# A change to a kernel

A Trainium2 kernel in raw Bass. Each change is traced through the code before it is run; then its result is given, and at the end why.

## The inputs

From the reference program:

~~~python
kernel_name = 'mk_early_fusion_d1_tok_img512_r4_a5b0e1'
~~~

The reference program's inputs, by name, type and shape:

~~~text
x: float32 [8, 32, 32, 29]
txt: float32 [8, 512, 128]
L0_tok_W: float32 [29, 128]
L0_attn_gamma: float32 [128]
L0_attn_beta: float32 [128]
L0_attn_Wq: float32 [128, 128]
L0_attn_bq: float32 [128]
L0_attn_Wk: float32 [128, 128]
L0_attn_bk: float32 [128]
L0_attn_Wv: float32 [128, 128]
L0_attn_bv: float32 [128]
L0_attn_Wpos: float32 [128, 128]
L0_attn_u_bias: float32 [8, 16]
L0_attn_v_bias: float32 [8, 16]
L0_attn_Wo: float32 [128, 128]
L0_attn_bo: float32 [128]
L0_ffn_Wr: float32 [128, 8]
L0_ffn_br: float32 [8]
L0_ffn_W1: float32 [8, 128, 512]
L0_ffn_W2: float32 [8, 128, 512]
L0_ffn_W3: float32 [8, 512, 128]
~~~

## The kernel

This version passes the check below. Parts that the changes do not touch are left out, as marked.

~~~python
from contextlib import ExitStack
import numpy as np
import concourse.bass as bass
from concourse import mybir
F32 = mybir.dt.float32
F16 = mybir.dt.float16
I32 = mybir.dt.int32
U32 = mybir.dt.uint32
ACT = mybir.ActivationFunctionType
ALU = mybir.AluOpType
AX = mybir.AxisListType
ds = bass.ds
P = 128
B = 8
S_IMG, S_TXT = 1024, 512
S = S_IMG + S_TXT
D = 128
NH, DH = 8, 16
# ... lines 19 to 22 left out
CH = 512
NT = S // P
NC = S // CH
TC = CH // P
NG = B * NT
# ... lines 28 to 30 left out
PART = 3 * DH
# ... lines 32 to 39 left out
VW = 2 * DH
DW = P + 1
class Chain:
# ... lines 43 to 49 left out
    def settle_apart(self):
        self.settle()
        self.eng.sem_inc(self.sem, 1)
# ... lines 53 to 57 left out
        def sb(name, shape, dt=F32):
            return c.enter_context(nc.sbuf_tensor(name, shape, dt))
# ... lines 60 to 125 left out
def embed_block(nc, ctx, io, g):
# ... lines 127 to 132 left out
    g.pick = kept("pick", [P, 2, 2, VW])
    g.s_tables = ctx.enter_context(nc.semaphore("tables"))
    with ExitStack() as c:
        def sb(name, shape, dt=F32):
            return c.enter_context(nc.sbuf_tensor(name, shape, dt))
        def bank(name):
            return c.enter_context(nc.psum_tensor(name, [P, CH], F32))
# ... lines 140 to 145 left out
        xt = sb("xt", [F_IN, 2, CH])
        h = sb("h", [P, NT, D])
        z = sb("z", [P, NT, D])
        z2 = [sb(f"z2_{p}", [P, NT, D]) for p in range(2)]
        st = sb("st", [P, NT, 6])
        mv = sb("mv", [P, NT, 2])
        std = sb("std", [P, NT])
        rstd = sb("rstd", [P, NT])
        var = sb("var", [P, NT])
# ... lines 155 to 157 left out
        vals = [sb(f"vals{p}", [P, NH, NT, VW]) for p in range(2)]
# ... lines 159 to 167 left out
        links = 2 * (2 * NT + 3)
# ... lines 169 to 175 left out
        with nc.Block() as block:
            @block.sync
            def _(sp):
# ... lines 179 to 205 left out
                for p in range(2):
                    sp.sem_inc(s_out[p], 16 * 7)
# ... lines 208 to 211 left out
            def _(pool):
# ... lines 213 to 218 left out
                def turn(b, p, nth, ahead, here):
                    for k in range(NC if here else 0):
                        cols = slice(k * CH, (k + 1) * CH)
# ... lines 222 to 228 left out
            def _(pe):
                pe.wait_ge(s_const, 48)
                def turn(b, p, nth, ahead, here):
# ... lines 232 to 246 left out
                    if here:
                        pe.wait_ge(s_z, b + 1)
                        for k in range(NC):
# ... lines 250 to 254 left out
                            pe.matmul(b_q[:, :], g.wt[:, 0, :], xn[:, k * CH:(k + 1) * CH], start=True, stop=True)
                            pe.matmul(b_k[:, :], g.wt[:, 1, :], xn[:, k * CH:(k + 1) * CH],
# ... lines 257 to 259 left out
                            for t in range(TC):
                                ins = pe.matmul(b_v[k][:, t * P:(t + 1) * P], xn[:, k * CH + t * P:k * CH + (t + 1) * P],
# ... lines 262 to 265 left out
            def _(act):
                act.sem_inc(s_full, 1)
                def turn(b, p, nth, ahead, here):
                    def root(n):
                        act.wait_ge(s_var, 2 * b + n + 3)
                        act.activation(std[:, :], var[:, :], ACT.Sqrt).then_inc(s_std, 1)
                    if ahead and not here:
                        root(0)
                        root(1)
                    if here:
                        for k in range(NC):
                            if ahead and k == NC - 1:
                                root(1)
                            cols = slice(k * CH, (k + 1) * CH)
                            act.wait_ge(s_zt, NC * b + k + 1)
                            act.activation(xn[:, cols], b_z[:, :], ACT.Identity, bias=g.beta[:, 0:1],
                                           scale=g.gamma[:, 0:1]).then_inc(s_xn, 1)
                            if ahead and k == 0:
                                root(0)
                            act.wait_ge(s_qk, NC * b + k + 1)
                            act.wait_ge(s_lo, NC * b + k + 1)
                            if k == 0:
                                act.wait_ge(s_out[p], 16 * 7 * (nth + 1))
                            for dst in (full, hi[p]):
                                act.activation(dst[:, 0, cols], b_q[:, :], ACT.Identity, bias=g.bqs[:, 0:1],
                                               scale=QSCALE)
                                ins = act.activation(dst[:, 1, cols], b_k[:, :], ACT.Identity, bias=g.bk[:, 0:1])
                            ins.then_inc(s_full, 1)
                all_turns(act, turn)
            @block.vector
            def _(dve):
                dve.sem_inc(s_vs, 1)
                dve.sem_inc(s_lo, NC)
                for p in range(2):
                    dve.memset(vals[p][:, :, :, :], 1.0)
                dve.wait_ge(s_const, 48)
                def turn(b, p, nth, ahead, here):
                    ch = Chain(dve, s_chain, links * (b + 1))
                    def parts(k):
                        dve.wait_ge(s_v, NC * b + k + 1)
                        if k == 0:
                            dve.wait_ge(s_out[p], 16 * 7 * (nth + 1))
                        dve.tensor_tensor(
                            vals[p][:, :, TC * k:TC * (k + 1), 0:DH],
                            b_v[k][:, :].rearrange("p (t h d) -> p h t d", t=TC, h=NH),
                            bvb[:, :].rearrange("p (h d) -> p h d", h=NH).unsqueeze(2).to_broadcast([P, NH, TC, DH]),
                            ALU.add).then_inc(s_vs, 1)
                    if not ahead:
                        for k in range(NC):
                            parts(k)
                        return
                    dve.wait_ge(s_x, 32 * (b + 2))
                    for q in range(2):
                        dve.wait_ge(s_xt, 2 * b + q + 3)
                        dve.tensor_copy(xt[:, q, :], b_xt[0:F_IN, :]).then_inc(s_xts, 1)
                        dve.wait_ge(s_emb, 2 * b + q + 3)
                        dve.tensor_tensor(h[:, TC * q:TC * (q + 1), :], b_emb[:, :].rearrange("p (t d) -> p t d", t=TC),
                                          pe_tok[:, TC * q:TC * (q + 1), :], ALU.add).then_inc(s_hpart, 1)
                    dve.wait_ge(s_hpart, 2 * b + 4)
                    dve.sem_inc(s_h0, 1)
                    for n, (src, dst) in enumerate(((h, z), (z, z2[1 - p]))):
                        for t in range(NT):
                            ch.add(dve.bn_stats(st[:, t, :], src[:, t, :]))
                        ch.settle_apart()
                        for t in range(NT):
                            ins = dve.bn_aggr(mv[:, t, :], st[:, t, :])
                            if t == NT - 1:
                                ch.add(ins)
                        ch.settle()
                        dve.tensor_scalar(var[:, :], mv[:, :, 1], EPS, None, ALU.add).then_inc(s_var, 1)
                        dve.wait_ge(s_std, 2 * b + n + 3)
                        ch.add(dve.reciprocal(rstd[:, :], std[:, :]))
                        ch.settle()
                        for t in range(NT):
                            ch.add(dve.tensor_scalar(dst[:, t, :], src[:, t, :], mv[:, t, 0:1], rstd[:, t:t + 1],
                                                     ALU.subtract, ALU.mult))
                        ch.settle()
                        dve.sem_inc(s_z if n else s_hread, 1)
                        if here:
                            parts(n)
                    if here:
                        parts(NC - 1)
                    assert ch.n == links
# ... lines 349 to 355 stand in the diff
        for _ in range(min(count, NT * NC - m)):
            steps.append(("PRE", m))
            m += 1
# ... lines 359 to 376 stand in the diff
LINKS_PREP = 2 * 4
def attend_block(nc, ctx, io, g):
    with ExitStack() as c:
        def sb(name, shape, dt=F32):
            return c.enter_context(nc.sbuf_tensor(name, shape, dt))
        def bank(name):
            return c.enter_context(nc.psum_tensor(name, [P, CH], F32))
        def sem(name):
            return ctx.enter_context(nc.semaphore("at_" + name))
        def pair(name, shape, dt=F32):
            return [sb(f"{name}{p}", shape, dt) for p in range(2)]
        tabs, rot, mask1, mask2, pick = g.tabs, g.rot, g.mask1, g.mask2, g.pick
        k3, q3 = pair("k3", [P, S], F16), pair("q3", [P, S], F16)
        vo, wp3 = pair("vo", [P, NT * VW]), pair("wp3", [PART, 2 * D], F16)
        ah, al = pair("ah", [P, S + 4], F16), pair("al", [P, S + 4], F16)
# ... lines 392 to 398 stand in the diff
        score = [bank(f"score{i}") for i in range(3)]
        pre = [bank(f"pre{i}") for i in range(2)]
        shared = [bank(f"shared{i}") for i in range(2)]
        o_bank = bank("o_bank")
        s_clear, s_ahead = sem("cleared"), sem("unit_ahead")
        s_load = [sem("loaded0"), sem("loaded1")]
        s_score, s_exp, s_pv, s_evac = sem("score"), sem("exp"), sem("pv"), sem("evac")
        s_pre, s_max, s_shared, s_sread = sem("pre"), sem("max"), sem("shared"), sem("shared_read")
        s_a, s_dg = sem("a_ready"), sem("diag_ready")
        s_nm, s_guard, s_blank = sem("nm"), sem("guard"), sem("blank_rows")
        s_cxout, s_cxfree, s_apart = sem("cx_stored"), sem("cx_free"), sem("apart")
        s_sums, s_copied, s_cx, s_vchain, s_af, s_ah, s_dt, s_hi = (sem(n) for n in ("sums", "context_copied", "context", "vector_chain", "turned", "turned_hi", "diag", "diag_hi"))
        order = unit_order()
        def scores(pe, n, p, u):
            k, t = n // NT, n % NT
            lo, hi = k * CH, (k + 1) * CH
            out = score[n % 3]
            pe.wait_ge(s_exp, u * STEPS + n + 1)
            keys = slice(t * P, (t + 1) * P)
            first = True
            a, b = max(lo, min(hi, t * P - 1)), max(lo, min(hi, t * P + P - 1))
            if lo < a:
                for tab, w in ((2, ah), (2, al), (3, ah)):
                    pe.matmul(out[:, 0:a - lo], tabs[:, tab, keys], w[p][:, lo + 2:a + 2], start=first, stop=False)
                    first = False
            if a < b:
                x = a - (t * P - 1)
                for w in (dgh, dgl):
                    pe.matmul(out[:, a - lo:b - lo], g.ident16[:, :], w[p][:, t, x:x + b - a], start=first,
                              stop=False)
                    first = False
            if b < hi:
                for tab, w in ((0, ah), (0, al), (1, ah)):
                    pe.matmul(out[:, b - lo:CH], tabs[:, tab, keys], w[p][:, b + 1:hi + 1], start=first, stop=False)
                    first = False
            if n == 0:
                pe.wait_ge(s_guard, 16 * (u + 1))
# ... lines 436 to 450 stand in the diff
            pe.matmul(shared[0][:, :], wp3[p][:, 0:D], q3[p][0:PART, cols], start=True, stop=True)
            pe.matmul(shared[1][:, :], wp3[p][:, D:2 * D], q3[p][0:PART, cols], start=True,
                      stop=True).then_inc(s_shared, 1)
        def diagonal(pe, j, p, use):
            pe.wait_ge(s_sread, use + 1)
            for side in range(2):
                for i in range(3):
                    t = 3 * j + i
                    keys = slice(t * P, (t + 1) * P)
                    for n, (tab, w) in enumerate(((2 * side, ah), (2 * side, al), (2 * side + 1, ah))):
                        ins = pe.matmul(shared[side][:, i * DW:(i + 1) * DW], tabs[:, tab, keys],
                                        w[p][:, t * P + side:t * P + side + DW], start=(n == 0), stop=(n == 2))
            ins.then_inc(s_shared, 1)
        def premax(pe, m, p, v):
            t, k = m // NC, m % NC
            lo, hi = k * CH, (k + 1) * CH
            out = pre[m % 2]
            rows = slice(t * P, (t + 1) * P)
            pe.wait_ge(s_max, v * STEPS + m + 1)
            pieces = []
            a, b = max(lo, min(hi, t * P)), max(lo, min(hi, t * P + P))
            if lo < a:
                pieces.append((lo, a, ah[p][:, t * P + 1:t * P + P + 1], tabs[:, 0, lo:a], P))
            if a < b:
                pieces.append((a, b, dgh[p][:, t, 1:DW], g.ident16[:, :], P))
            if b < hi:
                if b == t * P + P:
                    pieces.append((b, b + 1, ah[p][:, t * P + 2:t * P + P + 1], tabs[:, 2, b:b + 1], P - 1))
                    b += 1
                pieces.append((b, hi, ah[p][:, t * P + 2:t * P + P + 2], tabs[:, 2, b:hi], P))
            pe.matmul(out[:, :], q3[p][0:PART, rows], k3[p][0:PART, lo:hi], start=True, stop=False)
            for i, (x, y, w, r, rows_out) in enumerate(pieces):
                ins = pe.matmul(out[0:rows_out, x - lo:y - lo], w, r, start=False, stop=(i == len(pieces) - 1))
            ins.then_inc(s_pre, 1)
        def turns(eng, body, batch_end):
            with eng.Fori(0, B) as b:
                with eng.Fori(0, NH // HEADS) as hp:
                    for n in range(HEADS):
                        p, head = n % 2, hp * HEADS + n
                        u = b * NH + head
                        body(p=p, u=u, q=1 - p, v=u + 1, loads=b * (NH // 2) + hp * (HEADS // 2) + n // 2 + 1 + p,
                             use=b * SHARED_B + hp * (HEADS * SHARED) + SHARED * (n + 1), head=head,
                             links=b * (NH * LINKS_PREP) + hp * (HEADS * LINKS_PREP) + LINKS_PREP * (n + 1))
                batch_end(b)
        with nc.Block() as block:
            @block.sync
            def _(sp):
                def load(q, v, head):
                    sp.dma_start(k3[q][0:PART, :], io.QK[ds(v, 1), 1].rearrange("o r s -> (o r) s")).then_inc(s_load[q], 16)
                    sp.dma_start(q3[q][0:PART, :], io.QK[ds(v, 1), 0].rearrange("o r s -> (o r) s")).then_inc(s_load[q], 16)
                    sp.dma_start(wp3[q][:, :], io.WP3[ds(head, 1)].rearrange("o r s -> (o r) s")).then_inc(s_load[q], 16)
                    sp.dma_start(vo[q][:, :], io.VS[ds(v, 1)].rearrange("o r s -> (o r) s")).then_inc(s_load[q], 16)
                def guard(q, use):
                    sp.wait_ge(s_sread, use + SHARED + 1)
                    sp.dma_start(q3[q][PART:PART + 1, :], nmh[:, :]).then_inc(s_guard, 16)
                blank_rows = io.XS.rearrange("(u a r) d -> u a (r d)", u=UNITS, a=16)
                sp.wait_ge(s_clear, 2)
                load(0, 0, 0)
                sp.dma_start(io.QK[UNITS], io.QK[0]).then_inc(s_ahead, 16)
                sp.dma_start(io.VS[UNITS], io.VS[0]).then_inc(s_ahead, 16)
# ... lines 511 to 517 stand in the diff
                                 io.blank[p].rearrange("(a r) d -> a (r d)", a=16)).then_inc(s_blank, 16)
                turns(sp, body, lambda b: sp.wait_ge(s_ahead, 32))
                sp.wait_ge(s_guard, 16 * (UNITS + 1))
# ... lines 521 to 527 stand in the diff
                        scores(pe, n, p, u)
                    elif kind == "PV":
                        values(pe, n, p, u)
                    elif kind == "R":
                        if n == 0:
                            pe.wait_ge(s_load[q], loads * 64)
                        turned(pe, n, q, use + n)
                    elif kind == "X":
                        if n < NC:
                            pe.wait_ge(s_a, v * NC + n + 1)
                        diagonal(pe, n, q, use + 3 + n)
                    elif kind == "PRE":
                        if n % 9 == 0:
                            pe.wait_ge(s_dg, v * 4 + n // 9 + 1)
                        premax(pe, n, q, v)
                    elif kind == "GUARD":
                        pe.wait_ge(s_nm, v + 1)
                        pe.wait_ge(s_sread, use + 8)
                        pe.transpose(shared[0][0:NT, 0:P], nm[:, :], g.ident[:, :]).then_inc(s_shared, 1)
                for kind, n in PREPARE:
                    step(kind, n, None, None, 0, 0, 1, 0)
                def body(p, u, q, v, loads, use, head, links):
                    for kind, n in order:
                        step(kind, n, p, u, q, v, loads, use)
                def batch_end(b):
                    pe.wait_ge(s_evac, (b + 1) * (NH * NC) + 1)
                    pe.wait_ge(s_sread, b * SHARED_B + SHARED * (NH + 1) + 1)
                    for k in range(NC):
                        for what in (1, 0):
                            if k:
                                pe.wait_ge(s_copied, b * (2 * NC) + 2 * k - what)
                            for par in range(2):
                                for hh in range(NH // 2):
                                    ins = pe.matmul(shared[what][VW * hh:VW * (hh + 1), :], pick[:, what, par, :],
                                                    osb[:, 2 * hh + par, k * CH:(k + 1) * CH], start=(par == 0),
                                                    stop=(par == 1), tile_position=(0, VW * hh))
                            ins.then_inc(s_sums if what else s_shared, 1)
                turns(pe, body, batch_end)
            @block.scalar
            def _(act):
                act.sem_inc(s_exp, 3)
                act.sem_inc(s_cxfree, 1)
                act.wait_ge(s_clear, 8)
                def leading(kind, n, q, v):
                    if kind == "RC":
                        act.wait_ge(s_af, v * NC + n + 1)
                        act.activation(ah[q][:, n * CH + 1:(n + 1) * CH + 1], af[:, n, :], ACT.Identity).then_inc(s_ah, 1)
                    elif kind == "XC":
                        act.wait_ge(s_dt, v * 4 + n + 1)
                        act.activation(dgh[q][:, 3 * n:3 * n + 3, :], dt[:, n, :].rearrange("p (t x) -> p t x", t=3),
                                       ACT.Identity).then_inc(s_hi, 1)
                for kind, n in PREPARE:
                    leading(kind, n, 0, 0)
                def body(p, u, q, v, loads, use, head, links):
                    for kind, n in order:
                        leading(kind, n, q, v)
                        if kind == "S":
# ... lines 585 to 591 stand in the diff
                    for k in range(NC):
                        cols = slice(k * CH, (k + 1) * CH)
                        act.wait_ge(s_sums, b * NC + k + 1)
                        act.activation(sums[:, cols], shared[1][:, :], ACT.Identity).then_inc(s_copied, 1)
                        act.wait_ge(s_shared, b * SHARED_B + SHARED * (NH + 1) + k + 1)
                        act.activation(cx[:, cols], shared[0][:, :], ACT.Identity).then_inc(s_copied, 1)
                    act.wait_ge(s_copied, (b + 1) * (2 * NC))
                    act.sem_inc(s_sread, NC)
                turns(act, body, batch_end)
            @block.vector
            def _(dve):
                for q in range(2):
                    dve.memset(k3[q][32:64, :], 1.0).then_inc(s_clear, 1)
                    dve.memset(q3[q][32:64, :], 1.0).then_inc(s_clear, 1)
                    for w in (ah, al):
                        dve.memset(w[q][:, 0:1], 0.0)
                        dve.memset(w[q][:, S + 1:S + 4], 0.0).then_inc(s_clear, 1)
                dve.sem_inc(s_sread, 1)
                dve.sem_inc(s_max, 2)
                dve.sem_inc(s_evac, 1)
                dve.wait_ge(g.s_tables, 16 * 5)
                def step(ch, kind, n, p, u, q, v, use, head):
                    if kind == "R":
                        cols = slice(n * CH, (n + 1) * CH)
                        dve.wait_ge(s_shared, use + n + 1)
                        dve.scalar_tensor_tensor(ta[:, n, :], shared[0][:, :], g.rb[:, 0, head], rot[:, 0, cols],
                                                 ALU.add, ALU.mult)
                        dve.scalar_tensor_tensor(tb[:, n, :], shared[1][:, :], g.rb[:, 1, head], rot[:, 1, cols],
                                                 ALU.add, ALU.mult).then_inc(s_sread, 1)
                    elif kind == "X":
                        dve.wait_ge(s_shared, use + 3 + n + 1)
                        w = dt[:, n, :].rearrange("p (t x) -> p t x", t=3)
                        ch.add(dve.tensor_tensor(w, shared[0][:, 0:3 * DW].rearrange("p (t x) -> p t x", t=3),
                                                 mask1[:, :, :], ALU.mult))
                        ch.settle_apart()
                        dve.copy_predicated(w, mask2[:, :, :], shared[1][:, 0:3 * DW].rearrange(
                            "p (t x) -> p t x", t=3)).then_inc(s_sread, 1)
                        dve.wait_ge(s_sread, use + 3 + n + 2)
                        dve.sem_inc(s_dt, 1)
                    elif kind == "PRE":
                        dve.wait_ge(s_pre, v * STEPS + n + 1)
                        dve.tensor_reduce(part_max[:, n:n + 1], pre[n % 2][:, :], AX.X, ALU.max).then_inc(s_max, 1)
                    elif kind == "NM":
                        dve.wait_ge(s_max, v * STEPS + STEPS + 2)
                        dve.tensor_reduce(nm[:, :], part_max[:, :].rearrange("p (t k) -> p t k", k=NC), AX.X,
                                          ALU.max, negate=True).then_inc(s_nm, 1)
                    elif kind == "GUARD":
                        dve.wait_ge(s_shared, use + 8)
# ... lines 640 to 646 stand in the diff
                for kind, n in PREPARE:
                    step(ch, kind, n, None, None, 0, 0, 0, slice(0, 1))
                assert ch.n == LINKS_PREP
                def body(p, u, q, v, loads, use, head, links):
                    ch = Chain(dve, s_vchain, links)
                    for kind, n in order:
                        h = (None, head) if kind == "EV" else ds(head + 1, 1)
                        step(ch, kind, n, p, u, q, v, use, h)
                def batch_end(b):
                    for k in range(NC):
                        cols = slice(k * CH, (k + 1) * CH)
                        dve.wait_ge(s_copied, b * (2 * NC) + 2 * k + 2)
                        dve.reciprocal(sums[:, cols], sums[:, cols]).then_inc(s_cx, 1)
                        dve.wait_ge(s_cx, b * (2 * NC) + 2 * k + 1)
                        dve.tensor_tensor(cx[:, cols], cx[:, cols], sums[:, cols], ALU.mult).then_inc(s_cx, 1)
                turns(dve, body, batch_end)
            @block.gpsimd
            def _(pool):
                def step(kind, n, q, v, use):
                    if kind == "R":
                        pool.wait_ge(s_sread, use + n + 2)
                        pool.tensor_tensor(af[:, n, :], ta[:, n, :], tb[:, n, :], ALU.add).then_inc(s_af, 1)
                    elif kind == "RC":
                        cols = slice(n * CH + 1, (n + 1) * CH + 1)
                        pool.wait_ge(s_ah, v * NC + n + 1)
                        pool.tensor_tensor(al[q][:, cols], af[:, n, :], ah[q][:, cols], ALU.subtract).then_inc(s_a, 1)
                    elif kind == "XC":
                        pool.wait_ge(s_hi, v * 4 + n + 1)
                        pool.tensor_tensor(dgl[q][:, 3 * n:3 * n + 3, :], dt[:, n, :].rearrange("p (t x) -> p t x", t=3),
                                           dgh[q][:, 3 * n:3 * n + 3, :], ALU.subtract).then_inc(s_dg, 1)
                pool.wait_ge(s_clear, 8)
                for kind, n in PREPARE:
                    step(kind, n, 0, 0, 0)
                def body(p, u, q, v, loads, use, head, links):
                    for kind, n in order:
                        step(kind, n, q, v, use)
                def batch_end(b):
                    pool.wait_ge(s_cx, (b + 1) * (2 * NC))
                    pool.sem_inc(s_apart, 1)
                    pool.dma_start(io.CT[ds(b, 1)].rearrange("o p s -> (o p) s"), cx[:, :]).then_inc(s_cxout, 16)
                    pool.wait_ge(s_cxout, 16 * (b + 1))
                    pool.sem_inc(s_cxfree, 1)
                turns(pool, body, batch_end)
                pool.wait_ge(s_apart, B)
def project_block(nc, ctx, io, g):
    with ExitStack() as c:
        def sb(name, shape, dt=F32):
            return c.enter_context(nc.sbuf_tensor(name, shape, dt))
        def bank(name):
            return c.enter_context(nc.psum_tensor(name, [P, CH], F32))
        def sem(name):
            return ctx.enter_context(nc.semaphore("pr_" + name))
        ct = [sb(f"ct{k}", [P, CH]) for k in range(NC)]
        h0 = [sb(f"h0_{k}", [P, TC, D]) for k in range(NC)]
        h1 = [sb(f"h1_{k}", [P, TC, D]) for k in range(NC)]
        xn = [sb(f"xn_{k}", [P, TC, D]) for k in range(NC)]
        xnt = [sb(f"xnt{k}", [P, CH]) for k in range(NC)]
        bob, brb, wr = sb("bob", [P, D]), sb("brb", [P, NE]), sb("wr", [P, NE])
        st, mv = ([sb(f"{n}{k}", sh) for k in range(NC)] for n, sh in (("st2_", [P, TC, 6]), ("mv2_", [P, TC, 2])))
        var, std, rstd = ([sb(f"{n}2_{k}", [P, TC]) for k in range(NC)] for n in ("var", "std", "rstd"))
        b_o, b_t = ([bank(f"{n}{i}") for i in range(3)] for n in ("b_o", "b_t"))
        b_l = bank("b_l")
        s_const, s_o, s_hb, s_h1, s_var, s_std, s_xn, s_xt, s_xts, s_lg, s_lgr, s_chain = (
            sem(n) for n in ("const", "o_ready", "h_bias", "h1_done", "var", "std", "xn_done", "xt_ready",
                             "xt_copied", "logit_ready", "logit_read", "chain"))
        s_in, s_out = ([sem(f"{n}{k}") for k in range(NC)] for n in ("in", "stored"))
        links = 4
        def all_turns(eng, turn):
            def fixed(r):
                turn(r, r % NC, r // NC, lambda n: 0 <= r + n < NR)
            for r in range(-2, NC):
                fixed(r)
            with eng.Fori(0, B - 3) as i:
                for k in range(NC):
                    turn(NC * i + NC + k, k, i + 1, lambda n: True)
            for r in range(NR - 2 * NC, NR + 1):
                fixed(r)
        with nc.Block() as block:
            @block.sync
            def _(sp):
# ... lines 727 to 745 left out
                for k in range(NC):
                    sp.sem_inc(s_out[k], 32)
# ... lines 748 to 801 left out
            def _(dve):
                dve.sem_inc(s_lgr, 1)
                dve.wait_ge(s_const, 48)
                def turn(r, k, nth, has):
# ... lines 806 to 826 left out
                    else:
                        dve.sem_inc(s_chain, 3)
# ... lines 829 to 836 left out
                    else:
                        dve.sem_inc(s_chain, 1)
# ... lines 839 to 847 left out
def route_block(nc, ctx, io, g):
# ... lines 849 to 851 left out
    with ExitStack() as c:
        def sb(name, shape, dt=F32):
            return c.enter_context(nc.sbuf_tensor(name, shape, dt))
# ... lines 855 to 858 left out
        rank, index, before = sb("rank", [P, NE]), sb("index", [P, SLOTS]), sb("before", [P, NE, NE])
# ... lines 860 to 876 left out
        bc, bp = (c.enter_context(nc.psum_tensor(n, [P, CH], F32)) for n in ("bc", "bp"))
# ... lines 878 to 882 left out
        with nc.Block() as block:
# ... lines 884 to 922 left out
            def _(dve):
# ... lines 924 to 986 left out
                dve.sem_inc(s_tp, 1)
# ... lines 988 to 1003 left out
                dve.sem_inc(s_pos, 1)
# ... lines 1005 to 1013 left out
            def _(pool):
                pool.wait_ge(s_pos, 1)
                with pool.Fori(0, NR // RING) as i:
                    for p in range(RING):
                        r = RING * i + p
                        pool.wait_ge(s_row[p], 32 * (i + 1))
                        pool.sem_inc(s_apart, 1)
# ... lines 1021 to 1023 left out
                        pool.sem_inc(s_apart, 1)
# ... lines 1025 to 1030 left out
def expert_block(nc, ctx, io, g):
    with ExitStack() as c:
        def sb(name, shape, dt=F32):
            return c.enter_context(nc.sbuf_tensor(name, shape, dt))
        def bank(name):
            return c.enter_context(nc.psum_tensor(name, [P, CH], F32))
# ... lines 1037 to 1070 left out
        with nc.Block() as block:
# ... lines 1072 to 1095 left out
            def _(pool):
                def turn(i, m, has, e):
                    s = UNROLL * i + m
                    if has(-1):
# ... lines 1100 to 1102 left out
                        pool.sem_inc(s_apart, 1)
                        pool.tensor_copy(place[p][:, :], rows[n][:, 2 * D + 1:ROW]).then_inc(s_place, 1)
                        pool.wait_ge(s_place, s)
                        pool.sem_inc(s_apart, 1)
# ... lines 1107 to 1112 left out
                pool.sem_inc(s_final, 1)
# ... lines 1114 to 1166 left out
            def _(dve):
                dve.sem_inc(s_pr, 2)
                dve.sem_inc(s_ys, 1)
                dve.sem_inc(s_xts, 1)
# ... lines 1171 to 1190 left out
def program(nc, io):
    def dram(name, shape, dt=F32):
        return nc.dram_tensor(name, shape, dt, kind="Internal").ap()
    io.H0 = dram("h0_rows", (B, P, NT, D))
    io.QK = dram("qk_parts", (UNITS + 1, 2, PART, S), F16)
    io.VS = dram("v_rows", (UNITS + 1, P, NT * VW))
# ... lines 1197 to 1203 left out
        def sb(name, shape, dt=F32):
            return ctx.enter_context(nc.sbuf_tensor(name, shape, dt))
# ... lines 1206 to 1215 left out
def tables():
# ... lines 1217 to 1235 left out
    pick = np.zeros((P, 2, 2, VW), np.float32)
    for g in range(4):
        for what in range(2):
            for par in range(2):
                for d in range(DH):
                    pick[g * VW + what * DH + d, what, par, par * DH + d] = 1
# ... lines 1242 to 1284 left out
~~~

## The check

Each version is built for the chip and then run in the instruction-level simulator with its race detector on. The run must end, and the outputs must be finite and agree with the reference within bounds. A version can fail by a data race, a semaphore race, a deadlock, NaN or inf, wrong values, a read of memory that it has not written, or a refusal by the build. The simulator fills memory that was never written with NaN and refuses most reads of bytes that still belong to an earlier tile.

## Change 1, to the kernel above

~~~diff
--- before.py
+++ after.py
@@ -349,7 +349,7 @@
                 all_turns(dve, turn)
 def unit_order():
     after = {"R": (5, 7, 9), "RC": (7, 9, 11), "X": (10, 12, 14, 16), "XC": (11, 13, 15, 17), "EV": (14, 26),
-             "PV": (5, 9, 13, 17, 21, 25, 29), "NM": (32,), "GUARD": (34,)}
+             "PV": (13, 25), "NM": (32,), "GUARD": (34,)}
     steps, m = [], 0
     def maxima(count):
         nonlocal m
@@ -359,18 +359,17 @@
     for n in range(NT * NC):
         steps.append(("S", n))
         if n >= 16:
-            maxima(1 if n == 16 else 2)
+            maxima(3 if n in (20, 24, 28) else 2)
         for kind, places in after.items():
             if n in places:
                 steps.append((kind, places.index(n)))
-                if kind == "PV" and n >= 16:
-                    maxima(1)
     assert m == NT * NC
-    return steps + [("PV", NT * NC // TC - 2), ("PV", NT * NC // TC - 1), ("EV", NC - 1)]
+    return steps + [("PV", NC - 1), ("EV", NC - 1)]
 PREPARE = ([(kind, k) for kind in ("R", "RC") for k in range(NC)]
            + [(kind, j) for j in range(4) for kind in ("X", "XC")] + [("PRE", m) for m in range(NT * NC)]
            + [("NM", 0), ("GUARD", 0)])
 STEPS = NT * NC
+SLOTS_P = 6
 GROUPS = STEPS // TC
 SHARED = 3 + 4 + 1
 SHARED_B = SHARED * NH + NC
@@ -392,7 +391,7 @@
         dgh, dgl = pair("dgh", [P, NT, DW], F16), pair("dgl", [P, NT, DW], F16)
         ta, tb, af = sb("ta", [P, NC, CH]), sb("tb", [P, NC, CH]), sb("af", [P, NC, CH])
         dt = sb("dt", [P, 4, 3 * DW])
-        pt = sb("pt", [P, 8, CH])
+        pt = sb("pt", [P, TC * SLOTS_P, CH])
         part_max, nm, nmh = sb("part_max", [P, STEPS]), sb("nm", [P, NT]), sb("nmh", [NT, P], F16)
         osb = sb("osb", [P, NH, S])
         sums, cx = sb("sums", [P, S]), sb("cx", [P, S])
@@ -436,15 +435,15 @@
             pe.matmul(out[:, :], k3[p][0:PART + 1, keys], q3[p][0:PART + 1, lo:hi], start=False,
                       stop=True).then_inc(s_score, 1)
         def values(pe, q, p, u):
-            pe.wait_ge(s_exp, u * STEPS + TC * (q + 1) + 3)
-            if q % 3 == 0:
-                pe.wait_ge(s_evac, u * NC + q // 3 + 1)
-            for i in range(TC):
-                t = (TC * q + i) % NT
-                ins = pe.matmul(o_bank[VW * i:VW * (i + 1), :], vo[p][:, VW * t:VW * (t + 1)],
-                                pt[:, ((GROUPS * p + q) % 2) * TC + i, :], start=(q % 3 == 0), stop=(q % 3 == 2),
-                                tile_position=(0, VW * i))
-            ins.then_inc(s_pv, 1)
+            pe.wait_ge(s_exp, u * STEPS + NT * (q + 1) + 3)
+            pe.wait_ge(s_evac, u * NC + q + 1)
+            for g in range(NC):
+                for i in range(TC):
+                    t = TC * g + i
+                    ins = pe.matmul(o_bank[VW * i:VW * (i + 1), :], vo[p][:, VW * t:VW * (t + 1)],
+                                    pt[:, ((GROUPS * p + NC * q + g) % SLOTS_P) * TC + i, :], start=(g == 0),
+                                    stop=(g == NC - 1), tile_position=(0, VW * i))
+                ins.then_inc(s_pv, 1)
         def turned(pe, k, p, use):
             pe.wait_ge(s_sread, use + 1)
             cols = slice(k * CH, (k + 1) * CH)
@@ -511,7 +510,7 @@
                 guard(0, 0)
                 sp.wait_ge(s_clear, 8)
                 def body(p, u, q, v, loads, use, head, links):
-                    sp.wait_ge(s_pv, u * GROUPS + 2)
+                    sp.wait_ge(s_pv, u * GROUPS + SLOTS_P)
                     load(q, v, head + 1)
                     guard(q, use)
                     sp.dma_start(blank_rows[ds(u, 1)].rearrange("o a n -> (o a) n"),
@@ -521,7 +520,7 @@
                 sp.wait_ge(s_blank, 16 * UNITS)
             @block.tensor
             def _(pe):
-                pe.sem_inc(s_pv, 2)
+                pe.sem_inc(s_pv, SLOTS_P)
                 pe.wait_ge(g.s_tables, 16 * 5)
                 def step(kind, n, p, u, q, v, loads, use):
                     if kind == "S":
@@ -585,7 +584,7 @@
                             act.wait_ge(s_score, u * STEPS + n + 1)
                             if n % TC == 0:
                                 act.wait_ge(s_pv, u * GROUPS + n // TC + 1)
-                            act.activation(pt[:, (4 * ((GROUPS * p + n // TC) % 2)) + n % TC, :], score[n % 3][:, :],
+                            act.activation(pt[:, (TC * ((GROUPS * p + n // TC) % SLOTS_P)) + n % TC, :], score[n % 3][:, :],
                                            ACT.Exp).then_inc(s_exp, 1)
                 def batch_end(b):
                     act.wait_ge(s_cxfree, b + 1)
@@ -640,7 +639,7 @@
                         dve.tensor_copy(nmh[:, :], shared[0][0:NT, 0:P]).then_inc(s_sread, 1)
                     elif kind == "EV":
                         k = n
-                        dve.wait_ge(s_pv, u * GROUPS + 3 * k + 3 + 2)
+                        dve.wait_ge(s_pv, u * GROUPS + 3 * k + 3 + SLOTS_P)
                         dve.tensor_copy(osb[:, ds(head[1], 1), k * CH:(k + 1) * CH].rearrange("p o s -> p (o s)"),
                                         o_bank[:, :]).then_inc(s_evac, 1)
                 ch = Chain(dve, s_vchain)
~~~

### Trace

1. Hunks in order. `unit_order`: "PV" goes from seven places plus two tail entries to (13, 25) plus one tail entry; `maxima` counts change. `SLOTS_P = 6` is new. `pt` grows from 8 to 24 rows of CH. `values` takes all three groups of one column block k=q: one `s_exp` wait, one `s_evac` wait, three `s_pv` increments. SP's `s_pv` wait adds SLOTS_P where it added 2. PE's opening increment is 6. ACT writes `pt` at slot mod 6. The EV wait on `s_pv` adds SLOTS_P.

2. Constants: NT=12, NC=3, TC=4, STEPS=36, GROUPS=9. Does `assert m == NT * NC` hold? PRE totals after each n: 16:2, 17:4, 18:6, 19:8, 20:11, 21:13, 22:15, 23:17, 24:20, 25:22, 26:24, 27:26, 28:29, 29:31, 30:33, 31:35, 32:36 (capped by the `min`). All 36 are placed, and at n=32 they precede NM because `maxima` runs before the `after` loop. NM waits `v * STEPS + STEPS + 2`: 2 opening increments plus 36.

3. Are the PRE steps ready at their new places? Two now come at n=16, ahead of X 3. m=0 waits `s_dg` for XC 0 (place 11), m=9 (n=20) for XC 1 (13), m=18 (n=24) for XC 2 (15), m=27 (n=28) for XC 3 (17). `premax` reads `dgh[..][:, t]` with t=m//3, inside the three tiles that each wait covers. All of `ah` was awaited at X 2, place 14: `s_a >= v*NC + 3`. The two `pre` banks are guarded by `s_max >= v*36+m+1` against 2 opening increments, so reduction m-2 is done. Nothing uncovered.

4. Slot index agreement. ACT step n writes row `TC * ((9p + n//4) % 6) + n % TC`. PE reads `((9p + 3q + g) % 6)*4 + i`. For n = 12q+4g+i, n//4 = 3q+g, so both name the same row. Trips: p=0, n=0 gives row 0; p=0, n=20 (group 5) gives slot 5, rows 20 to 23; p=0, n=24 gives slot 0; p=1, n=0 gives 9%6=3; p=1, n=35 gives group 8, 17%6=5. Then the next unit has p=0 and true group 18, 18%6=0. The slot sequence stays cyclic across units and across the Fori edge, given that HEADS is even, as `hp * (HEADS // 2)` in `loads` implies.

5. Can ACT overwrite a slot still being read? Global group G=9u+n//4 waits `s_pv >= G+1`. The opening 6 means G-5 groups have completed, namely 0 to G-6. Slot G%6 was last used by G-6. First trips: groups 0 to 5 pass on the opening 6. Group 6 waits 7, met by the first increment of PV 0. Middle: unit 1 group 0 (G=9) waits 10, so group 3 is finished, part of PV 1. Last in a unit: group 8 waits 9u+9, so group 2 is finished. The increment is on the fourth matmul of each g; the Trainium skill's TensorE page says that matmuls complete in program order, so the other three column tiles are done too. The WAR is covered exactly, with no group to spare.

6. RAW on `pt`: `values` waits `u*36 + 12*(q+1) + 3`. The opening 3 plus steps 0 to 11 gives 36u+15 for q=0, which is equal; q=1 needs 36u+27; q=2 needs 36u+39. All twelve rows read are written.

7. Does this cycle? PE reaches PV 0 after S 13. S 13 waits `s_exp >= 36u+14`, exp 10. PV 0 needs exp 11, in group 2, waiting on group 9u-4, which is group 5 of the unit before, from its PV 1. Group 3 (n=12) waits on the earlier unit's group 6, from its tail PV, issued before S 0. Groups 4 and 5 need that unit's groups 7 and 8, also tail PV. PV 1 follows S 25 and needs exp 23, group 5, which needs nothing of this unit. Exp 24 needs group 0, issued at 13. Exp 32 needs group 2. The tail PV needs exp 35, whose score has been issued. No wait points forward.

8. DVE side. EV 0 at 14 follows X 2 on DVE; PE issues PV 0 at 13 and diagonal 2 at 14 without waiting for EV 0. PV 1 at 25 waits `s_evac >= 3u+2`: opening 1, 3u earlier evacuations, and EV 0. EV 1 at 26 waits `s_pv >= 9u+12`, which PV 1 brings to 6+9u+6. EV 2 waits 9u+15, which is 6+9u+9. PV 0 of the next unit waits 3u+4, EV 2. On DVE, the PREs at 14 to 25 need only PE work issued before PV 1 or PV 1's own predecessors; the two at n=25 are issued by PE ahead of PV 1. ACT does RC and XC as before. The chain clears.

9. `o_bank` accumulation: `start=(g == 0)` for the four tiles at partitions 32i. A start clears bits per bank and 32-partition quadrant, so the four column tiles do not clear each other's. Each gets g=0,1,2, with t=4g+i covering 0 to 11. The old q%3 gave the same twelve key tiles. Partitions (0, 32i) match the output starts. EV reads only after the third increment, and PE returns only after `s_evac`: no bank shared in time.

10. SP: `s_pv >= 9u + 6` means that all PVs of units before u are complete, so `vo[q]`, `k3[q]`, `q3[q]` of unit u-1 are free; the earlier scores precede that PV on PE. At u=0 it is met by the opening 6 alone. Later waits are met by one engine's ordered increments, so `s_pv` has no ambiguous value. The `osb` read in PE's `batch_end` comes before the next batch's PV 0, on which EV 0 waits, and `s_evac >= 24(b+1)+1` still counts 24 evacuations.

11. Space. `pt` goes from 16384 to 49152 bytes per partition. Block sum: k3, q3 12288; vo 3072; wp3 1024; ah, al 12320; dgh, dgl 12384; ta, tb, af 18432; dt 6192; pt 49152; part_max, nm, nmh 448; osb 49152; sums, cx 12288. Total 176752. Except pick, the kept tensors are declared in omitted lines, so they can only be estimated from use: among them tabs 4·S fp16 12288, rot 2·S fp32 12288, masks 3096, identities 768, wt 2048, small vectors about 100; pick takes 512. With these that makes about 207850 against about 208 KiB. About 5,000 bytes remain for the kept tensors not listed, and an unseen kept tensor above that would refuse the build. Nothing printed shows one.

12. Operand legality: the `pt` operands keep dtype and width 512, one bank per matmul, and `SLOTS_P` is a module constant defined before the blocks run. `values` has lost only waits for exps that its single wait now subsumes.

13. Weighing: the riskiest new access is ACT's write of `pt` slot G%6, closed by `act.wait_ge(s_pv, u * GROUPS + n // TC + 1)` against `pe.sem_inc(s_pv, SLOTS_P)`. The remaining doubt is the SBUF total, whose kept part is unseen. The forecast is a pass, with a refusal for space as the alternative.

Verdict before the run: it passes the check (chance of passing: 88 in 100).

### Result

The version passed the check.

## Why change 1 passed

A near version deadlocked:

~~~text
DeadlockException: Deadlock detected!
simulate(): machine quiescent with 8 timeline(s) still parked — deadlock:
  Core 0: DVE waits for an instruction of its own.
  The program has branches, so an instruction said to be still to come may never run.
  Core 0: DVE is stuck at I-6078 (TensorReduce, kernel.py:637): at_max (Sem139) is 72 and must be >= 74. DVE I-5921 (TensorReduce, kernel.py:634) adds 1 on each pass of its loop, and DVE is stuck in that loop at I-6078; 143 more instructions would add to it.
[cut]
~~~

From that version to this one:

~~~diff
--- before.py
+++ after.py
@@ -360,10 +360,8 @@
         steps.append(("S", n))
         if n >= 16:
-            maxima(1 if n == 16 else 2)
+            maxima(3 if n in (20, 24, 28) else 2)
         for kind, places in after.items():
             if n in places:
                 steps.append((kind, places.index(n)))
-                if kind == "PV" and n >= 16:
-                    maxima(1)
     assert m == NT * NC
     return steps + [("PV", NC - 1), ("EV", NC - 1)]
~~~

The easiest place to break is the quota of PRE steps before `"NM": (32,)`. DVE handles NM in program order and waits `v * STEPS + STEPS + 2`, which needs all 36 reductions of unit v.

With `maxima(3 if n in (20, 24, 28) else 2)`, places 16 to 32 offer 17·2 + 3 = 37, capped at 36. They run before the `after` loop at n=32.

The near version kept `maxima(1 if n == 16 else 2)` plus one extra per PV at n >= 16. The kernel before the change had four such PVs (17, 21, 25, 29): 33 + 4 = 37. With PV at (13, 25) only one counts: 33 + 1 = 34. PRE 34 and 35 then come at n=33, behind NM on the same queue.

The message fits exactly. `at_max` is 2 + 36 (the PREPARE pass) + 34 = 72, and the wait for v=1 is 36 + 36 + 2 = 74: "DVE waits for an instruction of its own". `assert m == NT * NC` does not catch this, because m still reaches 36. The rule comes from the code and the message.

The enlarged ring holds by `act.wait_ge(s_pv, u * GROUPS + n // TC + 1)` against an opening 6: group G waits until G-6 is read.

On a chip. No chip run of this version is shown, and a pass in the simulator leaves that open.

The trace in hindsight. The forecast was right. Step 2 decided it: it ran the quota to 36 at n=32 and tied it to NM's wait, the very point where the near version stopped. Steps 5 to 8 closed the ring and the evacuation waits; their counts recompute. Step 13 ranked the `pt` reuse as riskiest, while the near run shows the NM quota broke, a place step 2 had already closed. Step 4 rested on an even `HEADS`, which is not printed, and step 11 on an estimate of unseen kept tensors; its block sum of 176752 recounts. The accepted build settles the space doubt.

To carry over. When a schedule is generated by counters hooked on the places of another step, and those places change, recount how many producers precede the step that waits for all of them on the same queue; an assert on the final total does not check that order.
